# Hand-synchronised Bass kernel for a grouped conv with context bias, an int8 fake-quantised dense layer and a residual, pipelined over 32 tiles on five engines

A Trainium2 kernel in raw Bass, reviewed for correctness before it was run.

## The reference

~~~python
import numpy as np
import jax
import jax.numpy as jnp
def _softmax(x, axis=-1):
    return jax.nn.softmax(x, axis=axis)
def _gelu(x):
    return jax.nn.gelu(x, approximate=True)
def _silu(x):
    return jax.nn.silu(x)
def _sigmoid(x):
    return jax.nn.sigmoid(x)
def _layernorm(x, axis=-1, eps=1e-05):
    m = jnp.mean(x, axis=axis, keepdims=True)
    v = jnp.var(x, axis=axis, keepdims=True)
    return (x - m) / jnp.sqrt(v + eps)
def _scatter_add(tgt, idx, src, axis=0):
    return tgt.at[idx].add(src)
def _segment_sum(src, seg, n):
    return jax.ops.segment_sum(src, seg, n)
kernel_name = 'mk_adaln_ffn_d1_seqx_r4_39654d'
def setup_inputs(seed: int=0):
    np.random.seed(seed)
    _w = jnp.asarray
    def _rec_inputs():
        import jax
        import jax.numpy as jnp
        _rk = jax.random.key(seed)
        x = -0.000125 + 0.9999 * jax.random.normal(jax.random.fold_in(_rk, 1), (64, 64, 1024), jnp.float32)
        _lenS = 64 - jax.random.randint(jax.random.fold_in(_rk, 7), (64,), 0, max(1, 64 // 4) + 1, jnp.int32)
        _lenS2 = 64 - jax.random.randint(jax.random.fold_in(_rk, 8), (64,), 0, max(1, 64 // 4) + 1, jnp.int32)
        cond_128 = 0.0061147 + 1.02565 * jax.random.normal(jax.random.fold_in(_rk, 11), (64, 128), jnp.float32)
        fside_S_0 = -0.022604 + 0.987366 * jax.random.normal(jax.random.fold_in(_rk, 12), (64,), jnp.float32)
        return (x, cond_128, fside_S_0)
    x, cond_128, fside_S_0 = _rec_inputs()
    def _L0_cond_setup():
        import jax, jax.numpy as jnp
        import numpy as np
        from jax import lax
        N, C_IN, L = (32, 64, 1024)
        C_OUT, K, GROUPS = (64, 9, 4)
        C_DIM, PAD, STRIDE = (128, 4, 1)
        key = jax.random.key(seed)
        k1, k2, k3, k4, k5 = jax.random.split(key, 5)
        x = jax.random.normal(k1, (N, C_IN, L), dtype=jnp.float32)
        c = jax.random.normal(k2, (N, C_DIM), dtype=jnp.float32)
        weight = jax.random.normal(k3, (C_OUT, C_IN // GROUPS, K), dtype=jnp.float32)
        c_weight = jax.random.normal(k4, (C_OUT, C_DIM), dtype=jnp.float32)
        bias = jax.random.normal(k5, (C_OUT,), dtype=jnp.float32)
        return {'x': x, 'c': c, 'weight': weight, 'c_weight': c_weight, 'bias': bias}
    _L0_cond_all = _L0_cond_setup()
    _L0_cond_in = {k: v for k, v in _L0_cond_all.items() if k in ('weight', 'c_weight')}
    del _L0_cond_all
    def _L0_ffn_setup():
        import jax, jax.numpy as jnp
        import numpy as np
        def _fake_quant(x, bits, axis):
            bound = float(2 ** (bits - 1) - 1)
            absmax = jax.lax.stop_gradient(jnp.max(jnp.abs(x), axis=axis, keepdims=True))
            scale = absmax / bound
            scale = jnp.where(scale == 0.0, jnp.ones_like(scale), scale)
            s = x / scale
            clipped = jnp.clip(s, -bound, bound)
            rounded = clipped + jax.lax.stop_gradient(jnp.round(clipped) - clipped)
            return rounded * scale
        key = jax.random.key(seed)
        k1, k2, k3 = jax.random.split(key, 3)
        B, S, D, F = (4, 512, 1024, 1024)
        x = jax.random.normal(k1, (B, S, D), dtype=jnp.float32)
        kernel = jax.random.normal(k2, (D, F), dtype=jnp.float32) / np.sqrt(D)
        bias = jax.random.normal(k3, (F,), dtype=jnp.float32) * 0.01
        return {'x': x, 'kernel': kernel, 'bias': bias}
    _L0_ffn_all = _L0_ffn_setup()
    _L0_ffn_in = {k: v for k, v in _L0_ffn_all.items() if k in ('kernel', 'bias')}
    del _L0_ffn_all
    return {'x': x, 'cond_128': cond_128, 'fside_S_0': fside_S_0, 'L0_cond_weight': _L0_cond_in['weight'], 'L0_cond_c_weight': _L0_cond_in['c_weight'], 'L0_ffn_kernel': _L0_ffn_in['kernel'], 'L0_ffn_bias': _L0_ffn_in['bias']}
def reference(x, cond_128, fside_S_0, L0_cond_weight, L0_cond_c_weight, L0_ffn_kernel, L0_ffn_bias):
    import jax
    import jax.numpy as jnp
    def _L0_cond_ref(x, c, weight, c_weight, bias):
        import jax, jax.numpy as jnp
        import numpy as np
        from jax import lax
        N, C_IN, L = (32, 64, 1024)
        C_OUT, K, GROUPS = (64, 9, 4)
        C_DIM, PAD, STRIDE = (128, 4, 1)
        out = lax.conv_general_dilated(x, weight, window_strides=(STRIDE,), padding=[(PAD, PAD)], dimension_numbers=('NCH', 'OIH', 'NCH'), feature_group_count=GROUPS)
        ctx = jnp.einsum('nd,od->no', c, c_weight)
        out = out + ctx[:, :, None] + bias[None, :, None]
        return out
    def _L0_ffn_ref(x, kernel, bias):
        import jax, jax.numpy as jnp
        import numpy as np
        def _fake_quant(x, bits, axis):
            bound = float(2 ** (bits - 1) - 1)
            absmax = jax.lax.stop_gradient(jnp.max(jnp.abs(x), axis=axis, keepdims=True))
            scale = absmax / bound
            scale = jnp.where(scale == 0.0, jnp.ones_like(scale), scale)
            s = x / scale
            clipped = jnp.clip(s, -bound, bound)
            rounded = clipped + jax.lax.stop_gradient(jnp.round(clipped) - clipped)
            return rounded * scale
        xq = _fake_quant(x, bits=8, axis=-1)
        kq = _fake_quant(kernel, bits=8, axis=0)
        y = jnp.einsum('bsd,df->bsf', xq, kq)
        bq16 = _fake_quant(bias, bits=16, axis=-1)
        y = y + bq16[None, None, :]
        out = _fake_quant(y, bits=8, axis=-1)
        return out
    x = x + _L0_ffn_ref(_L0_cond_ref(x, cond_128, L0_cond_weight, L0_cond_c_weight, fside_S_0), L0_ffn_kernel, L0_ffn_bias)
    return x
_drawn_inputs = setup_inputs
def setup_inputs(seed=0):
    import zlib
    import numpy as np
    out = dict(_drawn_inputs(seed))
    spreads = {}
    factors = {'L0_ffn_bias': 52.705}
    for name, (base, spread) in spreads.items():
        noise = np.random.default_rng([zlib.crc32(name.encode()), seed]).standard_normal(out[name].shape)
        drawn = base * np.exp(spread * noise) if base else spread * noise
        out[name] = jnp.asarray(drawn.astype(out[name].dtype))
    for name, factor in factors.items():
        out[name] = (out[name] * factor).astype(out[name].dtype)
    return out
~~~

## The kernel

A first version; none has passed the check yet.

The kernel computes the grouped 9-tap convolution as PE matmuls on 8-position windows. It splits data and weights into float32r high and low parts for near-fp32 accuracy, and seeds each PSUM bank with the context term through a three-part bf16 matmul. It then quantises each row to integers, runs an exact bf16 integer matmul against the quantised kernel, rescales, adds the quantised bias, requantises and adds x. Work is software-pipelined over 32 tiles with parity buffers: a Python prologue and epilogue surround a `Fori` that handles two tiles per trip, and named semaphores order everything.

~~~python
from contextlib import ExitStack
import concourse.bass as bass
from concourse import mybir
ALU = mybir.AluOpType
ACT = mybir.ActivationFunctionType
F32 = mybir.dt.float32
F32R = mybir.dt.float32r
BF16 = mybir.dt.bfloat16
I16 = mybir.dt.int16
AX_X = mybir.AxisListType.X
P = 128
N, C, L = 64, 64, 1024
GROUPS, TAPS, C_DIM = 4, 9, 128
CG = C // GROUPS
Q = P // CG
BLOCKS = L // Q
WIN = BLOCKS + 1
PAD = TAPS // 2
TILES = N * C // P
NG = 2 * GROUPS
F = 1024
HALF = 512
PARTS = 3
CK = PARTS * TILES
TINY = 2.0 ** -126
LAG = 4
UNROLL = 2
def build(nc, xw, xr, wt, cond_t, cw_t, cond_bias, ker, bias, out):
    with ExitStack() as ctx:
        def sb(name, shape, dt):
            return ctx.enter_context(nc.sbuf_tensor(name, shape, dt))
        def ps(name, shape):
            return ctx.enter_context(nc.psum_tensor(name, shape, F32))
        def sem(name):
            return ctx.enter_context(nc.semaphore(name))
        ident = sb("ident", [P, P], F32)
        zeros = sb("zeros", [P, P], F32)
        select = sb("select", [CK, TILES], BF16)
        w_raw = sb("w_raw", [P, 2, Q, GROUPS, CG], F32)
        w_hi = sb("w_hi", [P, 2, GROUPS, Q, CG], F32R)
        w_lo = sb("w_lo", [P, 2, GROUPS, Q, CG], F32R)
        condt = sb("condt", [C_DIM, N], F32)
        cond3 = sb("cond3", [C_DIM, 2, PARTS, TILES], F32)
        cwt = sb("cwt", [C_DIM, C], F32)
        cbias = sb("cbias", [CK, C], F32)
        ctx_f = sb("ctx_f", [CK, 2, C], F32)
        ctx_rest = sb("ctx_rest", [CK, 2, 2, C], F32)
        ctx_part = sb("ctx_part", [CK, PARTS, 2, C], BF16)
        ctx3 = sb("ctx3", [CK, 2, C], BF16)
        k_raw = sb("k_raw", [P, Q, F], F32)
        k_max = sb("k_max", [P, F], F32)
        k_maxt = sb("k_maxt", [P, Q], F32)
        k_scale = sb("k_scale", [P, Q], F32)
        k_inv = sb("k_inv", [P, Q], F32)
        k_scale_b = sb("k_scale_b", [P, F], F32)
        k_inv_b = sb("k_inv_b", [P, F], F32)
        k_int = sb("k_int", [P, 2, F], I16)
        kq = sb("kq", [P, Q, F], BF16)
        b_row = sb("b_row", [P, F], F32)
        b_stat = sb("b_stat", [P, 4], F32)
        b_int = sb("b_int", [P, F], I16)
        bq = sb("bq", [P, F], F32)
        xwin = sb("xwin", [P, 2, NG * WIN], F32)
        x_hi = sb("x_hi", [P, 2, NG * WIN], F32R)
        x_lo = sb("x_lo", [P, 2, NG * WIN], F32R)
        col_max = sb("col_max", [P, P], F32)
        row_max = sb("row_max", [P, 2], F32)
        row_scale = sb("row_scale", [P, 2], F32)
        row_inv = sb("row_inv", [P, 2], F32)
        inv_b = sb("inv_b", [P, P], F32)
        a_int = sb("a_int", [P, Q, P], I16)
        a_t = sb("a_t", [P, 2, Q, P], BF16)
        y = sb("y", [P, 2, F], F32)
        y_max = sb("y_max", [P, 2], F32)
        y_scale = sb("y_scale", [P, 2], F32)
        y_inv = sb("y_inv", [P, 2], F32)
        y_int = sb("y_int", [P, 2, F], I16)
        xrow = sb("xrow", [P, 2, F], F32)
        o_sb = sb("o_sb", [P, 2, F], F32)
        conv_ps = ps("conv_ps", [P, 2, 2, HALF])
        dense_ps = ps("dense_ps", [P, 2, HALF])
        colt_ps = ps("colt_ps", [P, HALF])
        invb_ps = ps("invb_ps", [P, HALF])
        s = {name: sem(name) for name in (
            "w_in", "cond_in", "k_in", "b_in", "w_zero", "ident_zero", "ident_made", "select_made",
            "cond_made", "ctx_mm", "ctx_sum", "ctx_p1", "ctx_r1", "ctx_p2", "ctx_r2", "ctx_p3", "ctx_made",
            "w_hi_made", "w_made", "k_max_made", "k_turned", "k_maxt_made", "k_scale_made",
            "k_inv_made", "k_scale_spread", "k_scale_copied", "k_inv_spread", "k_inv_copied",
            "k_rounded", "k_made", "b_max_made", "b_scale_made", "b_inv_made", "b_rounded", "b_made",
            "hi_made", "lo_made", "conv_made", "col_max_made", "col_turned", "row_max_made",
            "row_scale_made", "row_inv_made", "inv_spread", "inv_copied", "a_rounded", "a_made",
            "dense_made", "scaled", "biased", "y_max_made", "y_scale_made", "y_inv_made",
            "y_rounded", "y_dequantised", "summed")}
        xwin_in = [sem("xwin_in0"), sem("xwin_in1")]
        xrow_in = [sem("xrow_in0"), sem("xrow_in1")]
        stored = [sem("stored0"), sem("stored1")]
        block = ctx.enter_context(nc.Block())
        def wait(eng, name, value):
            if isinstance(value, int) and value <= 0:
                return
            eng.wait_ge(s[name] if isinstance(name, str) else name, value)
        def steps(eng, step, first, last):
            lo = LAG + UNROLL
            hi = TILES - UNROLL
            for k in range(first, lo):
                step(k, k % UNROLL, k // UNROLL)
            with eng.Fori(lo // UNROLL, hi // UNROLL) as pair:
                for par in range(UNROLL):
                    step(pair * UNROLL + par, par, pair)
            for k in range(hi, last):
                step(k, k % UNROLL, k // UNROLL)
        def there(t):
            return not isinstance(t, int) or 0 <= t < TILES
        def transfers(pair, par, ahead):
            return pair + (par + ahead) // UNROLL + 1
        @block.sync
        def _(sp):
            for ns in range(2):
                sp.dma_start(xwin[:, ns, :], xw[ns]).then_inc(xwin_in[ns], 16)
            for part in range(4):
                sp.dma_start(k_raw[:, 2 * part:2 * part + 2, :],
                             ker.rearrange("(b q) f -> b q f", q=Q)[:, 2 * part:2 * part + 2, :]
                             ).then_inc(s["k_in"], 16)
            def step(k, par, pair):
                if there(k + 2):
                    wait(sp, "lo_made", k + 1)
                    sp.dma_start(xwin[:, par, :], xw[k + 2]).then_inc(xwin_in[par], 16)
                if there(k - 2):
                    wait(sp, "summed", k - 3)
                    sp.dma_start(xrow[:, par, :], xr[k - 2]).then_inc(xrow_in[par], 16)
                if there(k - 5):
                    wait(sp, "summed", k - 4)
                    sp.dma_start(out[k - 5], o_sb[:, 1 - par, :]).then_inc(stored[1 - par], 16)
            steps(sp, step, 0, TILES + LAG + 1)
            for par in range(2):
                sp.wait_ge(stored[par], 16 * (TILES // 2))
        @block.gpsimd
        def _(pool):
            pool.memset(w_raw[:], 0.0).then_inc(s["w_zero"], 1)
            pool.memset(zeros[:], 0.0).then_inc(s["ident_zero"], 1)
            pool.wait_ge(s["ident_zero"], 1)
            pool.affine_select(out=ident[:], in_=zeros[:], compare_op=ALU.not_equal, fill=1.0,
                               base=0, pattern=[[-1, P]], channel_multiplier=1
                               ).then_inc(s["ident_made"], 1)
            def step(k, par, pair):
                t = k + 1
                if there(t):
                    wait(pool, "hi_made", t + 1)
                    wait(pool, "conv_made", t - 1)
                    pool.tensor_tensor(x_lo[:, 1 - par, :], xwin[:, 1 - par, :],
                                       x_hi[:, 1 - par, :].bitcast(F32), ALU.subtract
                                       ).then_inc(s["lo_made"], 1)
                for t, h, p in ((k - 3, 1, 1 - par), (k - 2, 0, par)):
                    if h == 0 and there(k - 4):
                        wait(pool, "y_dequantised", k - 3)
                        wait(pool, xrow_in[par], 16 * transfers(pair, par, -4))
                        pool.tensor_tensor(o_sb[:, par, :], o_sb[:, par, :], xrow[:, par, :],
                                           ALU.add).then_inc(s["summed"], 1)
                    if there(t):
                        wait(pool, "b_made", 1)
                        wait(pool, "scaled", 2 * t + h + 1)
                        hs = slice(h * HALF, (h + 1) * HALF)
                        pool.tensor_tensor(y[:, p, hs], y[:, p, hs], bq[:, hs], ALU.add
                                           ).then_inc(s["biased"], 1)
            steps(pool, step, -1, TILES + LAG)
        @block.scalar
        def _(act):
            act.dma_start(condt[:], cond_t).then_inc(s["cond_in"], 16)
            act.dma_start(cwt[:], cw_t).then_inc(s["cond_in"], 16)
            act.dma_start(cbias[:], cond_bias.partition_broadcast(CK)).then_inc(s["cond_in"], 16)
            act.wait_ge(s["w_zero"], 1)
            for w in range(2 * Q):
                q0, q1 = max(0, w - TAPS + 1), min(Q - 1, w)
                k0 = TAPS - 1 - w + q0
                act.dma_start(w_raw[(w % Q) * CG:(w % Q + 1) * CG, w // Q, q0:q1 + 1],
                              wt[:, k0:k0 + q1 - q0 + 1]).then_inc(s["w_in"], 16)
            act.dma_start(b_row[:], bias.partition_broadcast(P)).then_inc(s["b_in"], 16)
            def hi_part(t, p, nth):
                wait(act, xwin_in[p], 16 * nth)
                wait(act, "conv_made", t - 1)
                act.copy(x_hi[:, p, :], xwin[:, p, :]).then_inc(s["hi_made"], 1)
            hi_part(0, 0, 1)
            act.wait_ge(s["w_in"], 16 * 2 * Q)
            for ch in range(2):
                act.copy(w_hi[:, ch], w_raw[:, ch].rearrange("p q g o -> p g q o")
                         ).then_inc(s["w_hi_made"], 1)
            hi_part(1, 1, 1)
            act.wait_ge(s["b_inv_made"], 1)
            act.activation(b_int[:], b_row[:], ACT.Copy, scale=b_stat[:, 2:3]
                           ).then_inc(s["b_rounded"], 1)
            act.wait_ge(s["b_rounded"], 1)
            act.activation(bq[:], b_int[:], ACT.Copy, scale=b_stat[:, 1:2]
                           ).then_inc(s["b_made"], 1)
            def step(k, par, pair):
                t = k + 1
                if there(t) and not (isinstance(t, int) and t < 2):
                    hi_part(t, 1 - par, transfers(pair, par, 1))
                t = k - 4
                if there(t):
                    wait(act, "y_dequantised", t - 1)
                    wait(act, "y_inv_made", t + 1)
                    act.activation(y_int[:, par], y[:, par, :], ACT.Copy, scale=y_inv[:, par:par + 1]
                                   ).then_inc(s["y_rounded"], 1)
                    wait(act, stored[par], 16 * (transfers(pair, par, -4) - 1))
                    wait(act, "y_rounded", t + 1)
                    act.activation(o_sb[:, par, :], y_int[:, par], ACT.Copy,
                                   scale=y_scale[:, par:par + 1]).then_inc(s["y_dequantised"], 1)
                if isinstance(k, int) and k == 1:
                    act.wait_ge(s["k_scale_spread"], 1)
                    act.copy(k_scale_b[:], dense_ps[:].rearrange("p h f -> p (h f)")
                             ).then_inc(s["k_scale_copied"], 1)
                    act.wait_ge(s["k_inv_spread"], 1)
                    act.copy(k_inv_b[:], dense_ps[:].rearrange("p h f -> p (h f)")
                             ).then_inc(s["k_inv_copied"], 1)
                t = k - 1
                if there(t):
                    wait(act, "inv_spread", t + 1)
                    wait(act, "a_rounded", t)
                    act.copy(inv_b[:], invb_ps[:, 0:P]).then_inc(s["inv_copied"], 1)
            steps(act, step, 0, TILES + LAG)
        @block.tensor
        def _(pe):
            pe.wait_ge(s["cond_made"], 1)
            for ns in range(2):
                mm = pe.matmul(colt_ps[0:CK, ns * C:(ns + 1) * C],
                               cond3[:, ns].rearrange("d p t -> d (p t)"), cwt[:],
                               start=True, stop=True)
            mm.then_inc(s["ctx_mm"], 1)
            def conv(t, p):
                wait(pe, "lo_made", t + 1)
                wait(pe, "a_rounded", t - 1)
                for ns in range(2):
                    bank = conv_ps[:, p, ns, :]
                    pe.matmul(bank, select[:, bass.ds(t, 1)].to_broadcast([CK, P]),
                              ctx3[:, ns].rearrange("k (g o) -> k g o", g=GROUPS).unsqueeze(2)
                              .to_broadcast([CK, GROUPS, Q, CG]),
                              start=True, stop=False, skip_group_check=True)
                    for g in range(GROUPS):
                        for ch in range(2):
                            at = (ns * GROUPS + g) * WIN + ch
                            hi, lo = x_hi[:, p, at:at + BLOCKS], x_lo[:, p, at:at + BLOCKS]
                            for x, w in ((lo, w_hi), (hi, w_lo), (hi, w_hi)):
                                mm = pe.matmul(bank[:, g * P:(g + 1) * P], x,
                                               w[:, ch, g].rearrange("p q o -> p (q o)"),
                                               start=False, stop=False, skip_group_check=True)
                mm.then_inc(s["conv_made"], 1)
            def turn_max(t):
                wait(pe, "col_max_made", t + 1)
                wait(pe, "row_max_made", t)
                pe.transpose(colt_ps[:, 0:P], col_max[:], ident[:]).then_inc(s["col_turned"], 1)
            def spread_inv(t, p):
                wait(pe, "row_inv_made", t + 1)
                wait(pe, "inv_copied", t)
                pe.matmul(invb_ps[:, 0:P], row_inv[:, p:p + 1].to_broadcast([P, P]), ident[:],
                          start=True, stop=True).then_inc(s["inv_spread"], 1)
            def dense(t, p, h):
                if h == 0:
                    wait(pe, "a_made", t + 1)
                wait(pe, "scaled", 2 * t - 1 + h)
                for q in range(Q):
                    mm = pe.matmul(dense_ps[:, h, :], a_t[:, p, q, :],
                                   kq[:, q, h * HALF:(h + 1) * HALF],
                                   start=(q == 0), stop=(q == Q - 1))
                mm.then_inc(s["dense_made"], 1)
            def kernel_scales():
                pe.wait_ge(s["k_max_made"], 1)
                flat = dense_ps[:].rearrange("p h f -> p (h f)")
                for j in range(F // P):
                    mm = pe.transpose(flat[:, j * P:(j + 1) * P], k_max[:, j * P:(j + 1) * P],
                                      ident[:])
                mm.then_inc(s["k_turned"], 1)
                for src, ready, done in ((k_scale, "k_inv_made", "k_scale_spread"),
                                         (k_inv, "k_scale_copied", "k_inv_spread")):
                    pe.wait_ge(s[ready], 1)
                    for j in range(F // P):
                        mm = pe.matmul(flat[:, j * P:(j + 1) * P],
                                       src[:, j:j + 1].to_broadcast([P, P]), ident[:],
                                       start=True, stop=True)
                    mm.then_inc(s[done], 1)
                pe.wait_ge(s["k_inv_copied"], 1)
            pe.wait_ge(s["ident_made"], 1)
            pe.wait_ge(s["w_made"], 1)
            pe.wait_ge(s["ctx_made"], 1)
            def step(k, par, pair):
                if there(k):
                    conv(k, par)
                if isinstance(k, int) and k == 1:
                    kernel_scales()
                if there(k - 1):
                    turn_max(k - 1)
                    spread_inv(k - 1, 1 - par)
                if isinstance(k, int) and k == 2:
                    pe.wait_ge(s["k_made"], Q)
                if there(k - 2):
                    dense(k - 2, par, 0)
                    dense(k - 2, par, 1)
            steps(pe, step, 0, TILES + LAG)
        @block.vector
        def _(dve):
            dve.wait_ge(s["cond_in"], 48)
            dve.tensor_copy(cond3[:], condt[:].rearrange("d (t n) -> d n t", n=2).unsqueeze(2)
                            .to_broadcast([C_DIM, 2, PARTS, TILES])).then_inc(s["cond_made"], 1)
            dve.wait_ge(s["ident_made"], 1)
            for part in range(PARTS):
                rows = slice(part * TILES, (part + 1) * TILES)
                dve.tensor_copy(select[rows, :], ident[rows, rows]).then_inc(s["select_made"], 1)
            dve.wait_ge(s["ctx_mm"], 1)
            dve.tensor_tensor(ctx_f[:], colt_ps[0:CK, 0:2 * C].rearrange("k (n c) -> k n c", n=2),
                              cbias[:].unsqueeze(1).to_broadcast([CK, 2, C]), ALU.add
                              ).then_inc(s["ctx_sum"], 1)
            dve.wait_ge(s["ctx_sum"], 1)
            dve.tensor_copy(ctx_part[:, 0], ctx_f[:]).then_inc(s["ctx_p1"], 1)
            dve.wait_ge(s["ctx_p1"], 1)
            dve.tensor_tensor(ctx_rest[:, 0], ctx_f[:], ctx_part[:, 0], ALU.subtract
                              ).then_inc(s["ctx_r1"], 1)
            dve.wait_ge(s["ctx_r1"], 1)
            dve.tensor_copy(ctx_part[:, 1], ctx_rest[:, 0]).then_inc(s["ctx_p2"], 1)
            dve.wait_ge(s["ctx_p2"], 1)
            dve.tensor_tensor(ctx_rest[:, 1], ctx_rest[:, 0], ctx_part[:, 1], ALU.subtract
                              ).then_inc(s["ctx_r2"], 1)
            dve.wait_ge(s["ctx_r2"], 1)
            dve.tensor_copy(ctx_part[:, 2], ctx_rest[:, 1]).then_inc(s["ctx_p3"], 1)
            dve.wait_ge(s["ctx_p3"], 1)
            dve.wait_ge(s["select_made"], PARTS)
            for part in range(PARTS):
                rows = slice(part * TILES, (part + 1) * TILES)
                ins = dve.tensor_copy(ctx3[rows], ctx_part[rows, part])
            ins.then_inc(s["ctx_made"], 1)
            dve.wait_ge(s["w_hi_made"], 2)
            for ch in range(2):
                ins = dve.tensor_tensor(w_lo[:, ch], w_raw[:, ch].rearrange("p q g o -> p g q o"),
                                        w_hi[:, ch].bitcast(F32), ALU.subtract)
            ins.then_inc(s["w_made"], 1)
            dve.wait_ge(s["b_in"], 16)
            dve.tensor_reduce(b_stat[:, 0:1], b_row[:], AX_X, ALU.max, apply_absolute_value=True
                              ).then_inc(s["b_max_made"], 1)
            dve.wait_ge(s["b_max_made"], 1)
            dve.tensor_scalar(b_stat[:, 1:2], b_stat[:, 0:1], 1.0 / 32767, TINY, ALU.mult, ALU.max
                              ).then_inc(s["b_scale_made"], 1)
            dve.wait_ge(s["b_scale_made"], 1)
            dve.reciprocal(b_stat[:, 2:3], b_stat[:, 1:2]).then_inc(s["b_inv_made"], 1)
            def kernel_quant():
                dve.wait_ge(s["k_in"], 64)
                dve.tensor_reduce(k_max[:], k_raw[:].rearrange("p q f -> p f q"), AX_X, ALU.max,
                                  apply_absolute_value=True).then_inc(s["k_max_made"], 1)
                dve.wait_ge(s["k_turned"], 1)
                dve.tensor_reduce(k_maxt[:], dense_ps[:].rearrange("p h (j b) -> p (h j) b", b=P),
                                  AX_X, ALU.max).then_inc(s["k_maxt_made"], 1)
                dve.wait_ge(s["k_maxt_made"], 1)
                dve.tensor_scalar(k_scale[:], k_maxt[:], 1.0 / 127, TINY, ALU.mult, ALU.max
                                  ).then_inc(s["k_scale_made"], 1)
                dve.wait_ge(s["k_scale_made"], 1)
                dve.reciprocal(k_inv[:], k_scale[:]).then_inc(s["k_inv_made"], 1)
            def kernel_round():
                dve.wait_ge(s["k_inv_copied"], 1)
                for q in range(Q):
                    dve.tensor_tensor(k_int[:, q % 2], k_raw[:, q], k_inv_b[:], ALU.mult
                                      ).then_inc(s["k_rounded"], 1)
                    dve.wait_ge(s["k_rounded"], q + 1)
                    dve.tensor_copy(kq[:, q], k_int[:, q % 2]).then_inc(s["k_made"], 1)
            def step(k, par, pair):
                t = k - 1
                if there(t):
                    wait(dve, "conv_made", t + 1)
                    wait(dve, "col_turned", t)
                    for ns in range(2):
                        ins = dve.tensor_reduce(
                            col_max[:, ns * C:(ns + 1) * C].rearrange("b (g o) -> b g o", g=GROUPS),
                            conv_ps[:, 1 - par, ns, :].rearrange("b (g q o) -> b g o q", q=Q, o=CG),
                            AX_X, ALU.max, apply_absolute_value=True)
                    ins.then_inc(s["col_max_made"], 1)
                if there(k - 3):
                    scale_half(k - 3, 1 - par, 1)
                if there(t):
                    p = 1 - par
                    wait(dve, "col_turned", t + 1)
                    dve.tensor_reduce(row_max[:, p:p + 1], colt_ps[:, 0:P], AX_X, ALU.max
                                      ).then_inc(s["row_max_made"], 1)
                    wait(dve, "row_max_made", t + 1)
                    dve.tensor_scalar(row_scale[:, p:p + 1], row_max[:, p:p + 1], 1.0 / 127, TINY,
                                      ALU.mult, ALU.max).then_inc(s["row_scale_made"], 1)
                    wait(dve, "row_scale_made", t + 1)
                    wait(dve, "inv_spread", t - 1)
                    dve.reciprocal(row_inv[:, p:p + 1], row_scale[:, p:p + 1]
                                   ).then_inc(s["row_inv_made"], 1)
                if isinstance(k, int) and k == 2:
                    kernel_round()
                if there(t):
                    wait(dve, "inv_copied", t + 1)
                    inv = inv_b[:].rearrange("b (n g o) -> b n g o", n=2, g=GROUPS)
                    for ns in range(2):
                        ins = dve.tensor_tensor(
                            a_int[:].rearrange("b q (n g o) -> b n g q o", n=2, g=GROUPS)[:, ns],
                            conv_ps[:, 1 - par, ns, :].rearrange("b (g q o) -> b g q o", q=Q, o=CG),
                            inv[:, ns].unsqueeze(2).to_broadcast([P, GROUPS, Q, CG]), ALU.mult)
                    ins.then_inc(s["a_rounded"], 1)
                    wait(dve, "a_rounded", t + 1)
                    wait(dve, "dense_made", 2 * t - 2)
                    dve.tensor_copy(a_t[:, 1 - par], a_int[:]).then_inc(s["a_made"], 1)
                if there(k - 2):
                    scale_half(k - 2, par, 0)
                t = k - 3
                if there(t):
                    p = 1 - par
                    wait(dve, "biased", 2 * t + 2)
                    dve.tensor_reduce(y_max[:, p:p + 1], y[:, p, :], AX_X, ALU.max,
                                      apply_absolute_value=True).then_inc(s["y_max_made"], 1)
                    wait(dve, "y_max_made", t + 1)
                    wait(dve, "y_dequantised", t - 1)
                    dve.tensor_scalar(y_scale[:, p:p + 1], y_max[:, p:p + 1], 1.0 / 127, TINY,
                                      ALU.mult, ALU.max).then_inc(s["y_scale_made"], 1)
                    wait(dve, "y_scale_made", t + 1)
                    dve.reciprocal(y_inv[:, p:p + 1], y_scale[:, p:p + 1]
                                   ).then_inc(s["y_inv_made"], 1)
            def scale_half(t, p, h):
                wait(dve, "dense_made", 2 * t + h + 1)
                wait(dve, "y_rounded", t - 1)
                if isinstance(t, int) and t == 0:
                    dve.wait_ge(s["k_scale_copied"], 1)
                hs = slice(h * HALF, (h + 1) * HALF)
                dve.scalar_tensor_tensor(out=y[:, p, hs], in0=dense_ps[:, h, :],
                                         scalar=row_scale[:, p:p + 1], in1=k_scale_b[:, hs],
                                         op0=ALU.mult, op1=ALU.mult).then_inc(s["scaled"], 1)
            kernel_quant()
            steps(dve, step, 0, TILES + LAG)
def kernel(x, cond_128, fside_S_0, L0_cond_weight, L0_cond_c_weight, L0_ffn_kernel, L0_ffn_bias):
    import numpy as np
    import concourse.bacc as bacc
    from concourse.bass_utils import run_bass_kernel_spmd
    x = np.ascontiguousarray(x)
    padded = np.pad(x, ((0, 0), (0, 0), (PAD, PAD)))
    windows = padded.reshape(TILES, 2, GROUPS, CG, WIN, Q).transpose(0, 5, 3, 1, 2, 4)
    taps = np.asarray(L0_cond_weight).reshape(GROUPS, CG, CG, TAPS)[..., ::-1].transpose(2, 3, 0, 1)
    arrays = {
        "x_windows": windows.reshape(TILES, P, NG * WIN),
        "x_rows": x.reshape(TILES, P, L),
        "taps": taps,
        "cond_t": np.asarray(cond_128).T,
        "c_weight_t": np.asarray(L0_cond_c_weight).T,
        "cond_bias": np.asarray(fside_S_0),
        "ffn_kernel": np.asarray(L0_ffn_kernel),
        "ffn_bias": np.asarray(L0_ffn_bias),
    }
    arrays = {k: np.ascontiguousarray(v) for k, v in arrays.items()}
    nc = bacc.Bacc("TRN2", target_bir_lowering=False, num_devices=1)
    args = [nc.dram_tensor(k, v.shape, mybir.dt.from_np(v.dtype), kind="ExternalInput").ap()
            for k, v in arrays.items()]
    out = nc.dram_tensor("out", (TILES, P, F), F32, kind="ExternalOutput").ap()
    build(nc, *args, out)
    got = run_bass_kernel_spmd(nc, [arrays], core_ids=[0])
    return got.results[0]["out"].reshape(N, C, F)
~~~

## The check

The check is the build for the chip, then a run in the instruction-level simulator with its race detector on. The run must end, and the outputs must be finite and agree with the reference within bounds. The ways it can end:

A. it passes
B. a data race: two accesses to the same memory (SBUF, PSUM or DRAM) that nothing orders, a PSUM bank conflict among them
C. a semaphore race: a wait that different increments can meet, or an increment or clear that is not ordered with a wait and can change what the wait sees
D. deadlock or hang: instructions wait on each other for ever, whether the build finds the cycle, the simulator stops, or the run times out
E. NaN or inf turns up in an output or on the way
F. wrong values: finite, but they differ from the reference by more than the check allows
G. a read of memory that was never written or still holds another tile's data, or an access out of bounds
H. the build refuses the kernel: no space, an operand or instruction that the hardware rules do not allow, or a check of the builder such as low-precision accumulation
I. the chip stops the program with an error

## The review, before the run

**Loop ranges.** `lo` is 6 and `hi` is 30, so `pair` runs 3..14 and k runs 6..29. In the loop `k + 2` reaches at most 31 and `k - 5` is at least 1, so `there()` may return True for every register value. The prologue and epilogue cover the rest: SP stops at k=36 (store 31), and Pool starts at k=-1 with par 1, which gives tile 0 slot 0.

**Parity buffers.**
- xwin: the refill waits `"lo_made", k + 1`, and lo(k) itself waited `hi_made`, so both readers are done.
- x_hi and x_lo: both writers wait `"conv_made", t - 1`, which is the conv of tile t-2.
- conv_ps: `"a_rounded", t - 1` covers DVE's last read of tile t-2.
- a_t: `"dense_made", 2 * t - 2` equals 2(t-2)+2, which is exact.
- dense_ps: `"scaled", 2 * t - 1 + h` equals 2(t-1)+h+1. DVE issues halves in the order (k-3,1), (k-2,0), so counts rise as 2t+h.
- y: `"y_rounded", t - 1` covers the last reader.
- o_sb: the stored wait is 16·(pair-2), the number of earlier stores of that parity.
- xrow: `transfers(pair, par, -4)` gives pair-1, which is correct for tile k-4.
- row_scale: `scale_half(k - 3, ...)` reads the slot before tile k-1 overwrites it in the same step.

**DMA semaphores.** `w_in` (256), `k_in` (64) and `cond_in` (48) are waited only at full count. A second transfer on xwin_in, xrow_in or stored is issued only after the first was waited for. Each compute semaphore has one incrementing engine.

**Same-engine hazards.** RAW chains on DVE and ACT carry self-waits (`row_max_made`, `y_rounded`, `k_rounded`). The single-buffered a_int is rewritten with no wait on `a_made`. But DVE waits for a later instruction of its own (`row_max_made`) before that rewrite.

**Deadlock.** PE step k needs `col_max(k-1)` and `scale_half(k-3,1)`, both early in DVE step k. DVE then needs ACT's `inv_b` copy. ACT step k needs only `y_inv_made` from DVE step k-1 before that copy. Pool's lo(k+1) needs ACT's first action in step k. The kernel-scale handshake (`k_turned`, `k_scale_spread`, `k_scale_copied`, `k_inv_copied`) sits at k=1 on PE and ACT, and DVE's wait for `k_turned` stands before its steps. The chain closes without a cycle.

**PSUM.** The banks are 4+2+1+1 = 8. PE and its readers use different banks or are ordered. The seed matmul has `start=True` over all 512 columns, so the later `start=False` matmuls accumulate. Several start=True outputs share a bank in `kernel_scales` and the context step. The Trainium skill's PSUM page says start clears bits, not data, and nothing accumulates there.

**Space.** SBUF is about 154 KB per partition, and there are 62 semaphores.

**Layout.** l + k = 8b + w with w = q + k. `k0 = TAPS - 1 - w + q0` selects the reversed tap correctly. The last window slice ends at 904+128 = 1032. The dense contraction uses d = 8b+q on both operands. The w_raw gaps are zeroed before its DMAs. The DVE patterns have at most three free dims.

**Numerics.** Integer sums stay at or below 127²·1024 ≈ 16.5M, under 2^24. The hi/lo split drops only lo·lo. Three bf16 parts hold the context term. Rounding depends on float-to-int16 conversion rounding to nearest. Reciprocal-multiply flips a few roundings compared with division.

**Least trusted.** The seed matmul pairs a 2-D `bank` with a rhs of `[CK, GROUPS, Q, CG]`, and its stationary operand is a register-indexed stride-0 broadcast. A builder that demands equal shapes would refuse it. Some of the float32r operands start at odd element offsets. They are 4-byte aligned, and the producers all write float32r tiles. Next comes the int16 rounding.

A 0.57, B 0.06, C 0.03, D 0.03, E 0.01, F 0.11, G 0.03, H 0.15, I 0.01

Forecast: A.

## The result

The version passed the check.

## Why

The pass shows that the build accepted the kernel and that the simulator found no race, hang or value out of bounds. No earlier try and no run with a part left out is shown. The reasons below are therefore read from the code, and every slip named is "not run".

**Loop and prologue.** `lo` is 6 and `hi` is 30. Inside the loop `k - 5` is at least 1 and `k + 2` at most 31, so `there()` may answer True for a register value. A larger look-ahead with the same `hi` would ask for a tile that does not exist.

**dense_ps.** PE refills half h of tile t after `wait(pe, "scaled", 2 * t - 1 + h)`. That equals 2(t-1)+h+1, the count once DVE has read the same half of tile t-1. The count identifies a half only because DVE issues `scale_half(k - 3, 1 - par, 1)` before `scale_half(k - 2, par, 0)`. Swapping those calls would leave the number unchanged but make it stand for the other half.

**conv_ps.** The seed matmul has `start=True` over all 512 columns of its bank. The tap matmuls use `start=False` and add onto it. The Trainium skill's PSUM page says such a start clears the written-bits of the whole bank in the quadrants it writes. A start on each group's first tap matmul would instead have overwritten that group's context term and cleared the bits of the other columns. Parity reuse is held by `wait(pe, "a_rounded", t - 1)`, which covers DVE's last read of tile t-2.

**Context term.** `cond3` repeats the condition columns three times, so row `part * TILES + t` of the sum belongs to tile t for every part. `select[rows, :]` is a 32×32 identity per part, and `ctx3[rows]` takes part number `part`. Column t of `select` therefore adds the three bf16 parts of tile t's context.

**Kernel scales.** `dense_ps` is borrowed three times before the first dense tile. `k_inv_made` follows DVE's read of the transposed maxima. `k_scale_copied` frees the banks for the inverse, and PE ends with `pe.wait_ge(s["k_inv_copied"], 1)`. On DVE, `kernel_quant()` stands before all its steps and waits for `k_turned`. On PE the matching transposes stand at k=1, behind two convs. Up to the end of those convs PE waits on `cond_made`, `ident_made`, `w_made`, `ctx_made` and `lo_made`. DVE has incremented `cond_made`, `ctx_made` and `w_made` before `kernel_quant()`, and Pool and ACT reach the increments behind the other two without needing `k_turned`. Moving `kernel_quant()` ahead of the `w_made` work would have closed a cycle.

**DMA slots.** The refill of `xwin` waits `"lo_made", k + 1`. ACT's write to `o_sb` waits 16·(pair-2) on `stored[par]`, exactly the earlier stores of that parity. Each slot of `xwin`, `xrow` and `o_sb` has its own semaphore, with one transfer in flight on it at a time.

**Numbers.** Quantised values are at most 127, exact in bf16, and 127²·1024 = 16,516,096 lies below 2^24. The integer product is thus exact in fp32.

**Not settled.** The result gives no error margin. It does not separate the effects of reciprocal-multiply, the dropped lo·lo product and the int16 rounding. It does not say which of the many waits are needed.

## On a chip

No run on a chip is shown. The quantisers depend on the fp32-to-int16 conversion of VectorE and ScalarE rounding to nearest, which nothing shown states for the silicon. The conv groups end with `stop=False`; the Trainium skill's PSUM page reports that the closing flag has no observable effect on trn2, so that point should carry over.

## The review in hindsight

The forecast was right. It rested in part on working out the reuse counts as numbers, such as `"scaled", 2 * t - 1 + h` together with the order in which DVE issues the halves, and checking the loop's range against `there()`.

Two steps were thinner than they read. "ACT step k needs only `y_inv_made` from DVE step k-1" leaves out `wait(act, "a_rounded", t)`. With t = k-1 that wait asks for tile k-2's rounding, which DVE also does in step k-1. The conclusion stands, but "only" is wrong.

The context path was passed with "Three bf16 parts hold the context term". The row order of `cond3`, `select` and `ctx3` was never traced, although a mismatch there would give finite wrong values. The copy into `cond3`, the copy loops for `select` and `ctx3`, and the context and seed matmuls that read them would have settled it.

The place it trusted least, the 2-D `bank` paired with a rhs of `[CK, GROUPS, Q, CG]`, was left open on reading and is answered only by the pass.

## What to carry to other kernels

When one semaphore counts several events per tile, write out the count each event reaches and check it against the order in which the producer issues them. When setup code borrows a pipeline's PSUM banks, follow every handover up to the pipeline's first use, and check that no setup wait depends, through the other engines' code, on work that stands after that wait on its own engine. When one seed matmul serves several accumulating column groups of a PSUM bank, check that its start, issued first, covers the columns and the partitions that the rest write, and that none of the rest starts again.
